# A change to a kernel

A Trainium2 kernel in raw Bass. Each change is traced through the code before it is run; then its result is given, and at the end why.

## The inputs

From the reference program:

~~~python
kernel_name = 'mk_dlrm_tower_d1_rec_r8_5a60a1'
~~~

The reference program's inputs, by name, type and shape:

~~~text
r_dense_proj: float32 [512, 128]
ids: int32 [512, 26]
tbl_0: float32 [1250, 128]
tbl_1: float32 [12500, 128]
tbl_2: float32 [1000, 128]
tbl_3: float32 [1000, 128]
tbl_4: float32 [1250, 128]
tbl_5: float32 [1250, 128]
tbl_6: float32 [1000, 128]
tbl_7: float32 [1000, 128]
tbl_8: float32 [1000, 128]
tbl_9: float32 [12500, 128]
tbl_10: float32 [125000, 128]
tbl_11: float32 [12500, 128]
tbl_12: float32 [1250, 128]
tbl_13: float32 [12500, 128]
tbl_14: float32 [12500, 128]
tbl_15: float32 [12500, 128]
tbl_16: float32 [1250, 128]
tbl_17: float32 [12500, 128]
tbl_18: float32 [12500, 128]
tbl_19: float32 [1000, 128]
tbl_20: float32 [1250, 128]
tbl_21: float32 [1000, 128]
tbl_22: float32 [1250, 128]
tbl_23: float32 [1000, 128]
tbl_24: float32 [1250, 128]
tbl_25: float32 [1000, 128]
W_top1: float32 [607, 512]
b_top1: float32 [512]
W_top2: float32 [512, 256]
b_top2: float32 [256]
W_top3: float32 [256, 1]
~~~

## The kernel

This version passes the check below.

~~~python
from contextlib import ExitStack
import concourse.bass as bass
from concourse import mybir
F32 = mybir.dt.float32
F32R = mybir.dt.float32r
I32 = mybir.dt.int32
ALU = mybir.AluOpType
ACT = mybir.ActivationFunctionType
P = 128
TILES = 4
D = 128
FEATURES = 26
VECS = FEATURES + 1
NPAIRS = VECS * (VECS - 1) // 2
S = 4
QUAD = P // S
GROUPS = P // S
UNIT = 8
UNITS = GROUPS // UNIT
GBANKS = 2
HID1, HID2 = 512, 256
HP = 125
ROUNDS = [[2], [3, 6], [7, 8], [19, 21], [23, 25], [0, 4], [5, 12]]
NK = [8, 8, 8, 8, 8, 10, 10]
NR = len(ROUNDS)
WIDE = 2
ONEHOT = [f for fs in ROUNDS for f in fs]
FIRST_OF = [sum(len(fs) for fs in ROUNDS[:r]) for r in range(NR)]
NH = len(ONEHOT)
MAXK = max(NK)
GATHERED = [f for f in range(FEATURES) if f not in ONEHOT]
BATCHES = [GATHERED[0:4], GATHERED[4:7], GATHERED[7:10], GATHERED[10:13]]
NB = len(BATCHES)
MAXB = max(len(b) for b in BATCHES)
PIECE = 2
PIECES = [(r, i) for r in range(NR) for i in range(NK[r] // PIECE)]
TSLOTS = 3
PSLOTS = 3
HOTS = PIECE * PSLOTS
GSLOTS = 6
FBANKS = 4
SLOT_OF = [0] + [f + 1 for f in GATHERED] + [f + 1 for f in ONEHOT]
FIRST_GATHERED = 1
FIRST_HOT = 1 + len(GATHERED)
HALF = VECS // 2
PAIR_COLS = HALF + 1
THIRDS = 3
THIRD = VECS // THIRDS
KROWS = THIRD * PAIR_COLS
def order_of_work():
    def gram(t, *units):
        return [("gram", t, u) for u in units]
    def batch(t, i):
        return [("batch", t, i)]
    def hot(r):
        return [("hot", r)]
    out = hot(0) + [("dense",)] + hot(1) + batch(0, 0) + batch(0, 1) + hot(2) + batch(0, 2) + batch(0, 3)
    out += hot(3) + batch(1, 0) + batch(1, 1) + hot(4) + batch(1, 2) + hot(5) + batch(1, 3) + batch(2, 0)
    out += hot(6) + batch(2, 1) + batch(2, 2) + gram(0, 0, 1, 2, 3)
    out += gram(1, 0) + batch(2, 3) + [("turn", 0)] + gram(1, 1) + [("l1", 0)] + gram(1, 2) + [("h1t", 0)]
    out += gram(1, 3) + [("l2", 0)] + gram(2, 0) + [("turn", 1)] + batch(3, 0) + gram(2, 1)
    out += [("l1", 1)] + gram(2, 2) + [("h1t", 1)] + batch(3, 1) + gram(2, 3) + [("l2", 1)] + batch(3, 2)
    out += [("turn", 2)] + batch(3, 3) + gram(3, 0) + [("l1", 2)] + gram(3, 1) + [("h1t", 2)] + gram(3, 2)
    out += [("l2", 2)] + gram(3, 3) + [("turn", 3), ("l1", 3), ("h1t", 3), ("l2", 3)]
    return out
STEPS = order_of_work()
FILLS = []
for step in STEPS:
    if step[0] == "hot":
        FILLS += [("fill", FIRST_OF[step[1]] + k) for k in range(len(ROUNDS[step[1]]))]
    elif step[0] in ("dense", "batch"):
        FILLS.append(step)
FILL_OF = {s: i for i, s in enumerate(FILLS)}
assert sorted(FILLS) == sorted([("dense",)] + [("fill", o) for o in range(NH)]
                               + [("batch", t, i) for t in range(TILES) for i in range(NB)])
LAST_FILL = [max(i for i, s in enumerate(FILLS) if s[0] != "batch" or s[1] == t) for t in range(TILES)]
BY_DVE = [s[0] == "batch" and i > FILL_OF["fill", NH - 1] for i, s in enumerate(FILLS)]
L2_BANK = FBANKS - 1
BANK_OF = [i % FBANKS if i <= FILL_OF["fill", NH - 1] else (i - FILL_OF["fill", NH - 1]) % (FBANKS - 1)
           for i in range(len(FILLS))]
FORMER = [max([j for j in range(i) if BANK_OF[j] == BANK_OF[i]], default=None) for i in range(len(FILLS))]
LAST_IN_L2 = max(i for i in range(len(FILLS)) if BANK_OF[i] == L2_BANK)
LANDS = [16 * sum(len(BATCHES[m % NB]) for m in range(n % GSLOTS, n + 1, GSLOTS)) for n in range(TILES * NB)]
def piece(r, i):
    return PIECES.index((r, i))
BC_LANDS = [16 * sum(len(ROUNDS[m]) for m in range(r % TSLOTS, r + 1, TSLOTS)) for r in range(NR)]
TABLE_LANDS = [2 * n for n in BC_LANDS]
def build(nc, ins, out):
    tables = [ins[f"tbl_{f}"] for f in range(FEATURES)]
    W1, W2 = ins["W_top1"], ins["W_top2"]
    assert all(tables[f].shape[0] == HP * NK[r] for r in range(NR) for f in ROUNDS[r])
    with ExitStack() as ctx:
        def sb(name, shape, dt):
            return ctx.enter_context(nc.sbuf_tensor(name, shape, dt))
        def sem(name):
            return ctx.enter_context(nc.semaphore(name))
        vec = sb("vec", [P, TILES, P, QUAD], F32)
        gathered = sb("gathered", [P, GSLOTS, MAXB, D], F32)
        dense = sb("dense", [P, TILES, D], F32)
        dense_t = sb("dense_t", [P, TILES, P], F32)
        ids_sb = sb("ids_sb", [P, TILES, FEATURES], I32)
        ident = sb("ident", [P, P], F32)
        row_id8_i = sb("row_id8_i", [P, 8], I32)
        row_id8 = sb("row_id8", [P, 8], F32)
        row_id10_i = sb("row_id10_i", [P, 10], I32)
        row_id10 = sb("row_id10", [P, 10], F32)
        tab_raw = sb("tab_raw", [P, TSLOTS, WIDE, MAXK * D], F32)
        ids_bc = sb("ids_bc", [P, TSLOTS, WIDE, TILES * P], I32)
        tab_hi = sb("tab_hi", [P, PSLOTS, WIDE, PIECE * D], F32R)
        tab_lo = sb("tab_lo", [P, PSLOTS, WIDE, PIECE * D], F32R)
        hot = sb("hot", [P, HOTS, WIDE, TILES * P], F32R)
        w1_raw = sb("w1_raw", [P, THIRDS, HID1], F32)
        w1_hi = sb("w1_hi", [P, THIRDS, HID1], F32R)
        w1_lo = sb("w1_lo", [P, THIRDS, HID1], F32R)
        w1_dense = sb("w1_dense", [P, HID1], F32)
        w1_second = sb("w1_second", [P, HID1], F32)
        w2_sb = sb("w2_sb", [P, 4, HID2], F32)
        b2_sb = sb("b2_sb", [1, HID2], F32)
        ones = sb("ones", [1, P], F32)
        ones_r = sb("ones_r", [1, P], F32R)
        b2_hi = sb("b2_hi", [1, HID2], F32R)
        b2_lo = sb("b2_lo", [1, HID2], F32R)
        w3_bc = sb("w3_bc", [P, HID2], F32)
        second = sb("second", [P, PAIR_COLS], I32)
        pairs = sb("pairs", [P, 2, PAIR_COLS, GROUPS], F32)
        by_sample = sb("by_sample", [P, 2, QUAD, PAIR_COLS], F32)
        turned_hi = sb("turned_hi", [P, 2, THIRDS, P], F32R)
        turned_lo = sb("turned_lo", [P, 2, THIRDS, P], F32R)
        h1 = sb("h1", [P, HID1], F32)
        h1t = sb("h1t", [P, 4, P], F32)
        y = sb("y", [P, TILES], F32)
        fill_ps = ctx.enter_context(nc.psum_tensor("fill_ps", [P, FBANKS, 512], F32))
        gram_ps = ctx.enter_context(nc.psum_tensor("gram_ps", [P, GBANKS, 512], F32))
        l1_ps = ctx.enter_context(nc.psum_tensor("l1_ps", [P, HID1], F32))
        turn_ps = ctx.enter_context(nc.psum_tensor("turn_ps", [P, 4, P], F32))
        l2_out = fill_ps[:, L2_BANK, 0:HID2]
        ids_landed = sem("ids_landed")
        dense_landed = sem("dense_landed")
        w1_landed = [sem(f"w1_landed{k}") for k in range(THIRDS)]
        dense_w1_landed = sem("dense_w1_landed")
        w2_landed = sem("w2_landed")
        w3_landed = sem("w3_landed")
        b2_landed = sem("b2_landed")
        second_landed = sem("second_landed")
        first_half_landed = sem("first_half_landed")
        table_landed = [sem(f"table_landed{i}") for i in range(TSLOTS)]
        bc_landed = [sem(f"bc_landed{i}") for i in range(TSLOTS)]
        batch_landed = [sem(f"batch_landed{i}") for i in range(GSLOTS)]
        ident_zeroed = sem("ident_zeroed")
        ident_made = sem("ident_made")
        row_ids_made = sem("row_ids_made")
        row_ids_cast = sem("row_ids_cast")
        pads_zeroed = sem("pads_zeroed")
        pairs_zeroed = sem("pairs_zeroed")
        bias_rows_set = sem("bias_rows_set")
        ones_set = sem("ones_set")
        tab_hi_made = sem("tab_hi_made")
        tab_lo_made = sem("tab_lo_made")
        hot_made = sem("hot_made")
        piece_used = sem("piece_used")
        fill_made = sem("fill_made")
        dense_turned = sem("dense_turned")
        fill_copied_act = sem("fill_copied_act")
        fill_copied_dve = sem("fill_copied_dve")
        gram_made = sem("gram_made")
        first_taken = sem("first_taken")
        second_taken = sem("second_taken")
        by_sample_made = sem("by_sample_made")
        turned = sem("turned")
        turned_hi_made = sem("turned_hi_made")
        turned_lo_made = sem("turned_lo_made")
        w1_summed = sem("w1_summed")
        w1_hi_made = sem("w1_hi_made")
        w1_lo_made = sem("w1_lo_made")
        b2_split = sem("b2_split")
        l1_made = sem("l1_made")
        h1_made = sem("h1_made")
        h1t_made = sem("h1t_made")
        h1t_copied = sem("h1t_copied")
        l2_made = sem("l2_made")
        y_made = sem("y_made")
        out_written = sem("out_written")
        def fill_copy(copy, step, bank):
            src = fill_ps[:, bank, :]
            if step[0] == "fill":
                return copy(vec[:, :, :, FIRST_HOT + step[1]].rearrange("p t (g s) -> p t g s", s=S),
                            src.rearrange("p (s g t) -> p t g s", t=TILES, s=S))
            if step[0] == "dense":
                return copy(vec[:, :, :, 0].rearrange("p t (g s) -> p t g s", s=S),
                            src.rearrange("p (t s g) -> p t g s", t=TILES, s=S))
            n = len(BATCHES[step[2]])
            first = FIRST_GATHERED + sum(len(b) for b in BATCHES[:step[2]])
            return copy(vec[:, step[1], :, first:first + n].rearrange("p (g s) n -> p n g s", s=S),
                        src[:, 0:n * P].rearrange("p (n s g) -> p n g s", n=n, s=S))
        def wait_copied(eng, i):
            n = sum(BY_DVE[:i + 1])
            eng.wait_ge(fill_copied_act, i + 1 - n)
            if n:
                eng.wait_ge(fill_copied_dve, n)
        def wait_piece_used(eng, c):
            r, i = PIECES[c]
            if i == NK[r] // PIECE - 1:
                eng.wait_ge(fill_made, FILL_OF["fill", FIRST_OF[r] + len(ROUNDS[r]) - 1] + 1)
            else:
                eng.wait_ge(piece_used, c + 1 - r)
        def gram_block(i, columns):
            return gram_ps[:, i % GBANKS, 0:UNIT * VECS].rearrange("p (g a) -> p a g", g=UNIT)[:, columns, :]
        def pair_block(t, u, columns):
            return pairs[:, t % 2, columns, UNIT * u:UNIT * (u + 1)]
        block = ctx.enter_context(nc.Block())
        @block.sync
        def _(sp):
            def load_tables(r):
                slot = r % TSLOTS
                if r >= TSLOTS:
                    sp.wait_ge(hot_made, PIECE * (piece(r - TSLOTS, 0) + NK[r - TSLOTS] // PIECE))
                for k, f in enumerate(ROUNDS[r]):
                    sp.dma_start(ids_bc[:, slot, k, :], ins["ids_t"][f:f + 1, :].to_broadcast([P, TILES * P])) \
                        .then_inc(bc_landed[slot], 16)
                if r >= TSLOTS:
                    sp.wait_ge(tab_lo_made, PIECE * (piece(r - TSLOTS, 0) + NK[r - TSLOTS] // PIECE))
                for k, f in enumerate(ROUNDS[r]):
                    src = tables[f].rearrange("(p k) d -> p (k d)", p=HP)
                    halves = [(0, NK[r] * D, table_landed[slot])]
                    if r == 0:
                        m = NK[0] // 2 * D
                        halves = [(0, m, first_half_landed), (m, 2 * m, table_landed[slot])]
                    for m, n, landed in halves:
                        for a, b in ((0, 112), (112, HP)):
                            sp.dma_start(tab_raw[a:b, slot, k, m:n], src[a:b, m:n]).then_inc(landed, 16)
            sp.dma_start(ids_sb[:], ins["ids"].rearrange("(q t) f -> q t f", t=TILES)).then_inc(ids_landed, 16)
            load_tables(0)
            load_tables(1)
            sp.dma_start(dense[:], ins["r_dense_proj"].rearrange("(q t) d -> q t d", t=TILES)) \
                .then_inc(dense_landed, 16)
            for r in range(2, NR):
                load_tables(r)
                if r == NR - 2:
                    for k in range(THIRDS):
                        sp.dma_start(w1_raw[:, k, :], ins["w1_pairs"][k]).then_inc(w1_landed[k], 16)
            sp.dma_start(w1_dense[:], W1[0:D, :]).then_inc(dense_w1_landed, 16)
            sp.dma_start(w1_second[:], W1[D + NPAIRS:D + NPAIRS + D, :]).then_inc(dense_w1_landed, 16)
            sp.dma_start(second[:], ins["second"]).then_inc(second_landed, 16)
            sp.dma_start(w2_sb[:], W2.rearrange("(k p) n -> p k n", p=P)).then_inc(w2_landed, 16)
            sp.dma_start(b2_sb[:], ins["b_top2"].rearrange("(a n) -> a n", a=1)).then_inc(b2_landed, 16)
            sp.dma_start(w3_bc[:], ins["W_top3"].rearrange("n o -> o n").to_broadcast([P, HID2])) \
                .then_inc(w3_landed, 16)
            sp.wait_ge(y_made, TILES)
            sp.dma_start(out.rearrange("(q t) o -> q (t o)", t=TILES), y[:]).then_inc(out_written, 16)
            sp.wait_ge(out_written, 16)
        @block.gpsimd
        def _(pool):
            nc.gpsimd.iota(row_id8_i[:], pattern=[[1, 8]], base=0, channel_multiplier=8).then_inc(row_ids_made, 1)
            nc.gpsimd.iota(row_id10_i[:], pattern=[[1, 10]], base=0, channel_multiplier=10) \
                .then_inc(row_ids_made, 1)
            nc.gpsimd.memset(ident[:], 0.0).then_inc(ident_zeroed, 1)
            pool.wait_ge(ident_zeroed, 1)
            nc.gpsimd.affine_select(out=ident[:], in_=ident[:], compare_op=ALU.not_equal, fill=1.0, base=0,
                                    pattern=[[-1, P]], channel_multiplier=1).then_inc(ident_made, 1)
            pool.wait_ge(ids_landed, 16)
            for t in range(TILES):
                for i in range(NB):
                    n = t * NB + i
                    if n >= GSLOTS:
                        pool.wait_ge(fill_made, FILL_OF["batch", (n - GSLOTS) // NB, (n - GSLOTS) % NB] + 1)
                    for j, f in enumerate(BATCHES[i]):
                        pool.indirect_dma_start(
                            out=gathered[:, n % GSLOTS, j, :], out_offset=None, in_=tables[f],
                            in_offset=bass.IndirectOffsetOnAxis(ap=ids_sb[:, t, f:f + 1], axis=0),
                        ).then_inc(batch_landed[n % GSLOTS], 16)
        @block.scalar
        def _(act):
            def split_piece(c):
                r, i = PIECES[c]
                if r == 0 and i == 0:
                    act.wait_ge(first_half_landed, 32)
                elif i == (NK[r] // PIECE // 2 if r == 0 else 0):
                    act.wait_ge(table_landed[r % TSLOTS], TABLE_LANDS[r])
                if c >= PSLOTS:
                    wait_piece_used(act, c - PSLOTS)
                n = len(ROUNDS[r])
                nc.scalar.copy(tab_hi[0:HP, c % PSLOTS, 0:n, :],
                               tab_raw[0:HP, r % TSLOTS, 0:n, PIECE * D * i:PIECE * D * (i + 1)]) \
                    .then_inc(tab_hi_made, 1)
            def copy_fill(i):
                act.wait_ge(fill_made, i + 1)
                if FILLS[i] == ("dense",):
                    nc.scalar.copy(dense_t[:], fill_ps[:, BANK_OF[i], :].rearrange("p (t q) -> p t q", t=TILES)) \
                        .then_inc(dense_turned, 1)
                fill_copy(nc.scalar.copy, FILLS[i], BANK_OF[i]).then_inc(fill_copied_act, 1)
            for c in range(PSLOTS):
                split_piece(c)
            for step in STEPS:
                kind = step[0]
                if kind == "hot":
                    r = step[1]
                    for i in range(NK[r] // PIECE - 1):
                        if piece(r, i) + PSLOTS < len(PIECES):
                            split_piece(piece(r, i) + PSLOTS)
                    for k in range(len(ROUNDS[r])):
                        copy_fill(FILL_OF["fill", FIRST_OF[r] + k])
                    if piece(r, NK[r] // PIECE - 1) + PSLOTS < len(PIECES):
                        split_piece(piece(r, NK[r] // PIECE - 1) + PSLOTS)
                    if r >= NR - THIRDS:
                        k = r - (NR - THIRDS)
                        act.wait_ge(w1_landed[k], 16)
                        nc.scalar.copy(w1_hi[:, k, :], w1_raw[:, k, :]).then_inc(w1_hi_made, 1)
                elif step in FILL_OF and not BY_DVE[FILL_OF[step]]:
                    copy_fill(FILL_OF[step])
                elif kind == "gram":
                    _, t, u = step
                    i = UNITS * t + u
                    act.wait_ge(gram_made, i + 1)
                    if i == 0:
                        act.wait_ge(pairs_zeroed, 1)
                    if t >= 2 and u == 0:
                        act.wait_ge(by_sample_made, t - 1)
                    nc.scalar.copy(pair_block(t, u, slice(0, PAIR_COLS)), gram_block(i, slice(HALF, VECS))) \
                        .then_inc(first_taken, 1)
                elif kind == "turn":
                    t = step[1]
                    act.wait_ge(turned, t + 1)
                    if t == 0:
                        act.wait_ge(bias_rows_set, 2)
                    if t >= 2:
                        act.wait_ge(l1_made, t - 1)
                    nc.scalar.copy(turned_hi[0:KROWS, t % 2, :, :], turn_ps[0:KROWS, 0:THIRDS, :]) \
                        .then_inc(turned_hi_made, 1)
                elif kind == "l1":
                    t = step[1]
                    act.wait_ge(l1_made, t + 1)
                    if t >= 1:
                        act.wait_ge(h1t_made, t)
                    nc.scalar.activation(h1[:], l1_ps[:], ACT.Relu).then_inc(h1_made, 1)
                elif kind == "h1t":
                    t = step[1]
                    act.wait_ge(h1t_made, t + 1)
                    if t >= 1:
                        act.wait_ge(l2_made, t)
                    nc.scalar.copy(h1t[:], turn_ps[:]).then_inc(h1t_copied, 1)
        @block.vector
        def _(dve):
            dve.wait_ge(row_ids_made, 2)
            nc.vector.tensor_copy(row_id8[:], row_id8_i[:]).then_inc(row_ids_cast, 1)
            nc.vector.tensor_copy(row_id10[:], row_id10_i[:]).then_inc(row_ids_cast, 1)
            nc.vector.memset(vec[:, :, :, VECS:QUAD], 0.0).then_inc(pads_zeroed, 1)
            dve.wait_ge(row_ids_cast, 2)
            for c, (r, i) in enumerate(PIECES):
                row_id, n, slot = row_id8 if NK[r] == 8 else row_id10, len(ROUNDS[r]), r % TSLOTS
                if i == 0:
                    dve.wait_ge(bc_landed[slot], BC_LANDS[r])
                if c >= PSLOTS:
                    wait_piece_used(dve, c - PSLOTS)
                for k in range(PIECE):
                    j = PIECE * i + k
                    nc.vector.tensor_scalar(hot[0:HP, (PIECE * c + k) % HOTS, 0:n, :], ids_bc[0:HP, slot, 0:n, :],
                                            row_id[0:HP, j:j + 1], None, ALU.is_equal).then_inc(hot_made, 1)
                    if k == 0:
                        dve.wait_ge(tab_hi_made, c + 1)
                    nc.vector.tensor_tensor(tab_lo[0:HP, c % PSLOTS, 0:n, k * D:(k + 1) * D],
                                            tab_raw[0:HP, slot, 0:n, j * D:(j + 1) * D],
                                            tab_hi[0:HP, c % PSLOTS, 0:n, k * D:(k + 1) * D].bitcast(F32),
                                            ALU.subtract).then_inc(tab_lo_made, 1)
            nc.vector.memset(pairs[:], 0.0).then_inc(pairs_zeroed, 1)
            nc.vector.memset(turned_hi[96:P, :, :, :].bitcast(F32), 1.0).then_inc(bias_rows_set, 1)
            nc.vector.memset(turned_lo[96:P, :, :, :].bitcast(F32), 0.0).then_inc(bias_rows_set, 1)
            nc.vector.memset(ones[:], 1.0).then_inc(ones_set, 1)
            dve.wait_ge(dense_w1_landed, 32)
            nc.vector.tensor_tensor(w1_dense[:], w1_dense[:], w1_second[:], ALU.add).then_inc(w1_summed, 1)
            dve.wait_ge(ones_set, 1)
            dve.wait_ge(b2_landed, 16)
            nc.vector.tensor_copy(ones_r[:], ones[:]).then_inc(b2_split, 1)
            nc.vector.tensor_copy(b2_hi[:], b2_sb[:]).then_inc(b2_split, 1)
            dve.wait_ge(b2_split, 2)
            nc.vector.tensor_tensor(b2_lo[:], b2_sb[:], b2_hi[:].bitcast(F32), ALU.subtract).then_inc(b2_split, 1)
            for k in range(THIRDS):
                dve.wait_ge(w1_hi_made, k + 1)
                nc.vector.tensor_tensor(w1_lo[:, k, :], w1_raw[:, k, :], w1_hi[:, k, :].bitcast(F32),
                                        ALU.subtract).then_inc(w1_lo_made, 1)
            dve.wait_ge(second_landed, 16)
            for step in STEPS:
                kind = step[0]
                if step in FILL_OF and BY_DVE[FILL_OF[step]]:
                    i = FILL_OF[step]
                    dve.wait_ge(fill_made, i + 1)
                    fill_copy(nc.vector.tensor_copy, step, BANK_OF[i]).then_inc(fill_copied_dve, 1)
                elif kind == "gram":
                    _, t, u = step
                    i = UNITS * t + u
                    dve.wait_ge(first_taken, i + 1)
                    nc.vector.copy_predicated(pair_block(t, u, slice(0, HALF)),
                                              second[:, 0:HALF].unsqueeze(2).to_broadcast([P, HALF, UNIT]),
                                              gram_block(i, slice(0, HALF))).then_inc(second_taken, 1)
                    if u == UNITS - 1:
                        dve.wait_ge(second_taken, i + 1)
                        if t >= 2:
                            dve.wait_ge(turned, t - 1)
                        nc.vector.transpose(by_sample[:, t % 2, :, :].rearrange("p n a -> p a n"),
                                            pairs[:, t % 2, :, :]) \
                            .then_inc(by_sample_made, 1)
                elif kind == "turn":
                    t = step[1]
                    dve.wait_ge(turned_hi_made, t + 1)
                    if t == 0:
                        dve.wait_ge(bias_rows_set, 2)
                    if t >= 2:
                        dve.wait_ge(l1_made, t - 1)
                    nc.vector.tensor_tensor(turned_lo[0:KROWS, t % 2, :, :], turn_ps[0:KROWS, 0:THIRDS, :],
                                            turned_hi[0:KROWS, t % 2, :, :].bitcast(F32), ALU.subtract) \
                        .then_inc(turned_lo_made, 1)
                elif kind == "l2":
                    t = step[1]
                    dve.wait_ge(l2_made, t + 1)
                    if t == 0:
                        dve.wait_ge(w3_landed, 16)
                    nc.vector.scalar_tensor_tensor(out=l2_out, in0=l2_out, scalar=0.0,
                                                   in1=w3_bc[:], op0=ALU.max, op1=ALU.mult,
                                                   accum_out=y[:, t:t + 1]).then_inc(y_made, 1)
        @block.tensor
        def _(pe):
            for step in STEPS:
                kind = step[0]
                if kind == "hot":
                    r = step[1]
                    n, fills = len(ROUNDS[r]), [FILL_OF["fill", FIRST_OF[r] + k] for k in range(len(ROUNDS[r]))]
                    for i in range(NK[r] // PIECE):
                        c, last_piece = piece(r, i), i == NK[r] // PIECE - 1
                        for f in range(n):
                            if i == 0 and FORMER[fills[f]] is not None:
                                wait_copied(pe, FORMER[fills[f]])
                            into = fill_ps[:, BANK_OF[fills[f]], :]
                            for k in range(PIECE):
                                if f == 0:
                                    pe.wait_ge(hot_made, PIECE * c + k + 1)
                                    pe.wait_ge(tab_lo_made, PIECE * c + k + 1)
                                first, last = i == 0 and k == 0, last_piece and k == PIECE - 1
                                one_hot = hot[0:HP, (PIECE * c + k) % HOTS, f, :]
                                nc.tensor.matmul(into, tab_hi[0:HP, c % PSLOTS, f, k * D:(k + 1) * D], one_hot,
                                                 start=first, stop=False)
                                used = nc.tensor.matmul(into, tab_lo[0:HP, c % PSLOTS, f, k * D:(k + 1) * D],
                                                        one_hot, start=False, stop=last)
                            if last_piece:
                                used.then_inc(fill_made, 1)
                            elif f == n - 1:
                                used.then_inc(piece_used, 1)
                elif kind in ("dense", "batch"):
                    i = FILL_OF[step]
                    into = fill_ps[:, BANK_OF[i], :]
                    if FORMER[i] is not None:
                        wait_copied(pe, FORMER[i])
                    if kind == "dense":
                        pe.wait_ge(ident_made, 1)
                        pe.wait_ge(dense_landed, 16)
                        vectors = [dense[:, t, :] for t in range(TILES)]
                    else:
                        n = step[1] * NB + step[2]
                        pe.wait_ge(batch_landed[n % GSLOTS], LANDS[n])
                        vectors = [gathered[:, n % GSLOTS, j, :] for j in range(len(BATCHES[step[2]]))]
                    for j, v in enumerate(vectors):
                        last = nc.tensor.transpose(into[:, j * P:(j + 1) * P], v, ident[:])
                    last.then_inc(fill_made, 1)
                elif kind == "gram":
                    _, t, u = step
                    i = UNITS * t + u
                    if i == 0:
                        pe.wait_ge(pads_zeroed, 1)
                    if u == 0:
                        wait_copied(pe, LAST_FILL[t])
                    if i >= GBANKS:
                        pe.wait_ge(second_taken, i - GBANKS + 1)
                    for g in range(UNIT):
                        for s in range(S):
                            own = vec[:, t, S * (UNIT * u + g) + s, :]
                            last = nc.tensor.matmul(
                                gram_ps[QUAD * s:QUAD * (s + 1), i % GBANKS, g * VECS:(g + 1) * VECS],
                                own, own[:, 0:VECS], start=True, stop=True)
                    last.then_inc(gram_made, 1)
                elif kind == "turn":
                    t = step[1]
                    pe.wait_ge(by_sample_made, t + 1)
                    if t >= 1:
                        pe.wait_ge(h1t_copied, t)
                    for k in range(THIRDS):
                        last = nc.tensor.transpose(turn_ps[0:KROWS, k, :],
                                                   by_sample[:, t % 2, THIRD * k:THIRD * (k + 1), :]
                                                   .rearrange("p n a -> p (n a)"), ident[:])
                    last.then_inc(turned, 1)
                elif kind == "l1":
                    t = step[1]
                    if t == 0:
                        pe.wait_ge(w1_summed, 1)
                        pe.wait_ge(dense_turned, 1)
                        pe.wait_ge(w1_hi_made, THIRDS)
                        pe.wait_ge(w1_lo_made, THIRDS)
                    else:
                        pe.wait_ge(h1_made, t)
                    nc.tensor.matmul(l1_ps[:], dense_t[:, t, :], w1_dense[:], start=True, stop=False)
                    pe.wait_ge(turned_hi_made, t + 1)
                    for k in range(THIRDS):
                        nc.tensor.matmul(l1_ps[:], turned_hi[:, t % 2, k, :], w1_hi[:, k, :], start=False, stop=False)
                        nc.tensor.matmul(l1_ps[:], turned_hi[:, t % 2, k, :], w1_lo[:, k, :], start=False, stop=False)
                    pe.wait_ge(turned_lo_made, t + 1)
                    for k in range(THIRDS):
                        last = nc.tensor.matmul(l1_ps[:], turned_lo[:, t % 2, k, :], w1_hi[:, k, :], start=False,
                                                stop=(k == THIRDS - 1))
                    last.then_inc(l1_made, 1)
                elif kind == "h1t":
                    t = step[1]
                    pe.wait_ge(h1_made, t + 1)
                    pe.wait_ge(turned_lo_made, t + 1)
                    for k in range(4):
                        last = nc.tensor.transpose(turn_ps[:, k, :], h1[:, k * P:(k + 1) * P], ident[:])
                    last.then_inc(h1t_made, 1)
                elif kind == "l2":
                    t = step[1]
                    if t == 0:
                        pe.wait_ge(b2_split, 3)
                        pe.wait_ge(w2_landed, 16)
                        wait_copied(pe, LAST_IN_L2)
                    else:
                        pe.wait_ge(y_made, t)
                    nc.tensor.matmul(l2_out, ones_r[:], b2_hi[:], start=True, stop=False)
                    nc.tensor.matmul(l2_out, ones_r[:], b2_lo[:], start=False, stop=False)
                    pe.wait_ge(h1t_copied, t + 1)
                    for k in range(4):
                        last = nc.tensor.matmul(l2_out, h1t[:, k, :], w2_sb[:, k, :],
                                                start=False, stop=(k == 3))
                    last.then_inc(l2_made, 1)
def takes_second(n, k):
    return k < HALF and k < n <= k + HALF
def second_columns(np):
    own = np.zeros((QUAD, PAIR_COLS), np.int32)
    for n in range(VECS):
        for k in range(PAIR_COLS):
            own[n, k] = takes_second(n, k)
    return np.tile(own, (S, 1))
def pair_rows(np, w1, b1):
    laid = np.zeros((THIRDS, P, w1.shape[1]), w1.dtype)
    row_of = {}
    for m in range(VECS):
        for n in range(m + 1, VECS):
            row_of[m, n] = D + len(row_of)
    for n in range(VECS):
        for k in range(PAIR_COLS):
            m = k if takes_second(n, k) else k + HALF
            if 1 <= (n - m) % VECS <= HALF:
                a, b = sorted((SLOT_OF[m], SLOT_OF[n]))
                laid[n // THIRD, PAIR_COLS * (n % THIRD) + k] = w1[row_of.pop((a, b))]
    assert not row_of
    laid[0, KROWS] = b1
    return laid
def kernel(**inputs):
    import numpy as np
    import concourse.bacc as bacc
    from concourse.bass_utils import run_bass_kernel_spmd as run
    nc = bacc.Bacc("TRN2", target_bir_lowering=False, num_devices=1)
    arrays, aps = {}, {}
    laid_out = {name: np.ascontiguousarray(a) for name, a in inputs.items()}
    laid_out["ids_t"] = np.ascontiguousarray(laid_out["ids"].T)
    laid_out["w1_pairs"] = pair_rows(np, laid_out["W_top1"], laid_out["b_top1"])
    laid_out["second"] = second_columns(np)
    for name, a in laid_out.items():
        arrays[f"in_{name}"] = a
        aps[name] = nc.dram_tensor(f"in_{name}", a.shape, mybir.dt.from_np(a.dtype), kind="ExternalInput").ap()
    out = nc.dram_tensor("out_y", (TILES * P, 1), F32, kind="ExternalOutput").ap()
    build(nc, aps, out)
    r = run(nc, [arrays], core_ids=[0])
    return r.results[0]["out_y"]
~~~

## The check

Each version is built for the chip and then run in the instruction-level simulator with its race detector on. The run must end, and the outputs must be finite and agree with the reference within bounds. A version can fail by a data race, a semaphore race, a deadlock, NaN or inf, wrong values, a read of memory that it has not written, or a refusal by the build. The simulator fills memory that was never written with NaN and refuses most reads of bytes that still belong to an earlier tile.

## Change 1, to the kernel above

~~~diff
--- before.py
+++ after.py
@@ -20,8 +20,8 @@
 GBANKS = 2
 HID1, HID2 = 512, 256
 HP = 125
-ROUNDS = [[2], [3, 6], [7, 8], [19, 21], [23, 25], [0, 4], [5, 12]]
-NK = [8, 8, 8, 8, 8, 10, 10]
+ROUNDS = [[2], [3], [6], [7, 8], [19, 21], [23, 25], [0, 4], [5, 12]]
+NK = [8, 8, 8, 8, 8, 8, 10, 10]
 NR = len(ROUNDS)
 WIDE = 2
 ONEHOT = [f for fs in ROUNDS for f in fs]
@@ -54,16 +54,19 @@
         return [("batch", t, i)]
     def hot(r):
         return [("hot", r)]
-    out = hot(0) + [("dense",)] + hot(1) + batch(0, 0) + batch(0, 1) + hot(2) + batch(0, 2) + batch(0, 3)
-    out += hot(3) + batch(1, 0) + batch(1, 1) + hot(4) + batch(1, 2) + hot(5) + batch(1, 3) + batch(2, 0)
-    out += hot(6) + batch(2, 1) + batch(2, 2) + gram(0, 0, 1, 2, 3)
-    out += gram(1, 0) + batch(2, 3) + [("turn", 0)] + gram(1, 1) + [("l1", 0)] + gram(1, 2) + [("h1t", 0)]
-    out += gram(1, 3) + [("l2", 0)] + gram(2, 0) + [("turn", 1)] + batch(3, 0) + gram(2, 1)
+    out = hot(0) + hot(1) + batch(0, 0) + hot(2) + [("dense",)] + batch(0, 1) + hot(3) + batch(0, 2) + batch(0, 3)
+    out += hot(4) + batch(1, 0) + hot(5) + batch(1, 1) + batch(1, 2) + hot(6) + batch(1, 3) + batch(2, 0)
+    out += hot(7) + batch(2, 1) + gram(0, 0, 1, 2, 3)
+    out += gram(1, 0) + batch(2, 2) + [("turn", 0)] + gram(1, 1) + [("l1", 0)] + gram(1, 2) + [("h1t", 0)]
+    out += batch(2, 3) + gram(1, 3) + [("l2", 0)] + gram(2, 0) + [("turn", 1)] + batch(3, 0) + gram(2, 1)
     out += [("l1", 1)] + gram(2, 2) + [("h1t", 1)] + batch(3, 1) + gram(2, 3) + [("l2", 1)] + batch(3, 2)
     out += [("turn", 2)] + batch(3, 3) + gram(3, 0) + [("l1", 2)] + gram(3, 1) + [("h1t", 2)] + gram(3, 2)
     out += [("l2", 2)] + gram(3, 3) + [("turn", 3), ("l1", 3), ("h1t", 3), ("l2", 3)]
     return out
 STEPS = order_of_work()
+AFTER_GRAM = {(2, 3, 0): 1, (2, 3, 1): 2, (2, 3, 2): 4, (3, 0, 0): 5, (3, 0, 1): 6, (3, 1, 0): 7, (3, 1, 2): 8,
+              (3, 2, 1): 10, (3, 3, 1): 11}
+AFTER_L1 = {(3, 0, 3): 1, (3, 2, 2): 2}
 FILLS = []
 for step in STEPS:
     if step[0] == "hot":
@@ -190,8 +193,8 @@
                             src.rearrange("p (t s g) -> p t g s", t=TILES, s=S))
             n = len(BATCHES[step[2]])
             first = FIRST_GATHERED + sum(len(b) for b in BATCHES[:step[2]])
-            return copy(vec[:, step[1], :, first:first + n].rearrange("p (g s) n -> p n g s", s=S),
-                        src[:, 0:n * P].rearrange("p (n s g) -> p n g s", n=n, s=S))
+            return copy(vec[:, step[1], :, first:first + n].rearrange("p (g s) n -> p g s n", s=S),
+                        src[:, 0:n * P].rearrange("p (n s g) -> p g s n", n=n, s=S))
         def wait_copied(eng, i):
             n = sum(BY_DVE[:i + 1])
             eng.wait_ge(fill_copied_act, i + 1 - n)
@@ -221,20 +224,16 @@
                     sp.wait_ge(tab_lo_made, PIECE * (piece(r - TSLOTS, 0) + NK[r - TSLOTS] // PIECE))
                 for k, f in enumerate(ROUNDS[r]):
                     src = tables[f].rearrange("(p k) d -> p (k d)", p=HP)
-                    halves = [(0, NK[r] * D, table_landed[slot])]
-                    if r == 0:
-                        m = NK[0] // 2 * D
-                        halves = [(0, m, first_half_landed), (m, 2 * m, table_landed[slot])]
-                    for m, n, landed in halves:
-                        for a, b in ((0, 112), (112, HP)):
-                            sp.dma_start(tab_raw[a:b, slot, k, m:n], src[a:b, m:n]).then_inc(landed, 16)
+                    first = NK[0] // 2 * D if r == 0 else 0
+                    for a, b in ((0, 112), (112, HP)):
+                        sp.dma_start(tab_raw[a:b, slot, k, first:NK[r] * D], src[a:b, first:]) \
+                            .then_inc(table_landed[slot], 16)
             sp.dma_start(ids_sb[:], ins["ids"].rearrange("(q t) f -> q t f", t=TILES)).then_inc(ids_landed, 16)
-            load_tables(0)
-            load_tables(1)
-            sp.dma_start(dense[:], ins["r_dense_proj"].rearrange("(q t) d -> q t d", t=TILES)) \
-                .then_inc(dense_landed, 16)
-            for r in range(2, NR):
+            for r in range(NR):
                 load_tables(r)
+                if r == TSLOTS - 1:
+                    sp.dma_start(dense[:], ins["r_dense_proj"].rearrange("(q t) d -> q t d", t=TILES)) \
+                        .then_inc(dense_landed, 16)
                 if r == NR - 2:
                     for k in range(THIRDS):
                         sp.dma_start(w1_raw[:, k, :], ins["w1_pairs"][k]).then_inc(w1_landed[k], 16)
@@ -264,12 +263,21 @@
                     if n >= GSLOTS:
                         pool.wait_ge(fill_made, FILL_OF["batch", (n - GSLOTS) // NB, (n - GSLOTS) % NB] + 1)
                     for j, f in enumerate(BATCHES[i]):
+                        if (t, i, j) in AFTER_GRAM:
+                            pool.wait_ge(gram_made, AFTER_GRAM[t, i, j])
+                        if (t, i, j) in AFTER_L1:
+                            pool.wait_ge(l1_made, AFTER_L1[t, i, j])
                         pool.indirect_dma_start(
                             out=gathered[:, n % GSLOTS, j, :], out_offset=None, in_=tables[f],
                             in_offset=bass.IndirectOffsetOnAxis(ap=ids_sb[:, t, f:f + 1], axis=0),
                         ).then_inc(batch_landed[n % GSLOTS], 16)
         @block.scalar
         def _(act):
+            half = NK[0] // 2 * D
+            for a, b in ((0, 112), (112, HP)):
+                act.dma_start(tab_raw[a:b, 0, 0, 0:half],
+                              tables[ONEHOT[0]].rearrange("(p k) d -> p (k d)", p=HP)[a:b, 0:half]) \
+                    .then_inc(first_half_landed, 16)
             def split_piece(c):
                 r, i = PIECES[c]
                 if r == 0 and i == 0:
~~~

### Trace

1. Hunks in order.
   - ROUNDS/NK: the `[3, 6]` round becomes `[3]` and `[6]`. NR goes from 7 to 8, and pieces, LANDS lists, slots and semaphore targets are recomputed.
   - STEPS: reordered. `dense` moves from after hot(0) to after hot(2), so batch(0,0) precedes it. batch(2,2) and batch(2,3) move later. AFTER_GRAM and AFTER_L1 are new.
   - fill_copy: the batch branch changes dimension order, on vec and fill_ps.
   - load_tables: round 0 loads only its second half on SP. The dense load follows load_tables(2).
   - Pool: extra waits on gram_made and l1_made before some gathers.
   - ACT: issues two DMAs for the first half of table 2 into tab_raw slot 0, incrementing first_half_landed.

2. Rounds. Six rounds of 4 pieces and two of 5 give 34 pieces. In `eng.wait_ge(piece_used, c + 1 - r)`, c=4 (round 1, i=0) gives 4: three non-last pieces of round 0 plus this one. For c=3 the last-piece branch waits on fill_made instead. ONEHOT keeps its order, so SLOT_OF and the column positions are unchanged. For slot 0, BC_LANDS is 16 (r=0), 48 (r=3, two tables), 80 (r=6), and TABLE_LANDS is 32, 96, 160. Each table issues two DMAs of 16, which agrees.

3. Can a later round's DMAs fill an earlier round's count on table_landed? load_tables(3) waits hot_made 2*4=8 and tab_lo_made 8. tab_lo for round 0 follows tab_hi, and ACT made piece 2's tab_hi only after `act.wait_ge(table_landed[r % TSLOTS], TABLE_LANDS[r])`. All round-0 DMAs have landed by then, so the count cannot be met early.

4. First half on ACT. half = 8//2*128 = 512, so columns 0:512 come through ACT, in two DMAs of 16, and split_piece(0) waits 32. Pieces 0 and 1 cover 0:512. Piece 2 starts at 512 and waits table_landed 32. SP writes 512:1024 from `src[a:b, first:]`, width 512. Shapes match, every byte has a writer, and the regions are disjoint. A plain DMA from ACT is HWDGE and allowed.

5. fill_copy. The destination becomes [P,32,4,n] with steps 128, 32, 1; the source has steps 1, 32, 128. Element (g,s,n) still pairs vec row 4g+s with column n*128+32s+g. It is the same mapping with three free dimensions, as before.

6. Fill indices: 0 fill0, 1 fill1, 2 batch(0,0), 3 fill2, 4 dense, 5 batch(0,1), 6-7 hot(3), 8-9 batches (0,2) and (0,3), 10-11 hot(4), 12 batch(1,0), 13-14 hot(5), 15-16 batches (1,1) and (1,2), 17-18 hot(6), 19-20 batches (1,3) and (2,0), 21-22 hot(7). Then batch(2,1) is 23 in bank 1 with FORMER 21; (2,2) is 24 in bank 2, FORMER 22; (2,3) is 25 in bank 0, FORMER 20. LAST_IN_L2 is 19. wait_copied takes each count from BY_DVE. ACT, DVE and PE all walk STEPS in the same order, so no bank is overwritten early.

7. Could the new Pool waits close a cycle? Grams number 1-4 (t=0), 5, 6, 7, 8 (t=1), and so on. batch(2,3) needs gram_made up to 4; on PE it follows gram 7. batch(3,0) needs 6 and l1_made 1; it follows gram 9 and l1 0. batch(3,1) needs 8 and follows gram 11. batch(3,2) needs 10 and l1_made 2; it follows gram 12 and l1 1. batch(3,3) needs 11. Every target lies earlier in PE's own order, and batches are gathered in step order. Both semaphores are raised by PE alone. No deadlock and no ambiguous increment.

8. w1. ACT waits w1_landed[0] at the end of hot(5). SP issues it after load_tables(6), which needs only round 3's hots and lows, finished long before. It closes.

9. The dense move. Its load needs only load_tables(0..2), which have no waits, and the PE step waits `dense_landed`. But that step also holds `pe.wait_ge(ident_made, 1)`. Which lines read ident? `nc.tensor.transpose(into[:, j * P:(j + 1) * P], v, ident[:])` serves both dense and batch, and the wait sits inside `if kind == "dense":`. Previously dense came before every batch on PE, so one wait covered all. Now PE runs hot(0), hot(1), batch(0,0), hot(2), dense. At batch(0,0), i=2 and FORMER is None, so the only wait is `pe.wait_ge(batch_landed[n % GSLOTS], LANDS[n])`, with n=0 and value 64.

10. Does something else order ident's writer before that read?
    - hot(0) and hot(1) on PE waited hot_made and tab_lo_made. DVE behind these waited `row_ids_made` 2, but both iotas come before the ident memset on Pool, so nothing about ident follows.
    - ACT's tab_hi path comes from DMAs on ACT and SP and carries nothing about ident from Pool.
    - batch_landed comes from Pool's indirect DMAs, issued after the affine_select. Between them Pool waits only `ids_landed`, raised by an SP DMA. Pool never waits ident_made.

11. Does Pool program order suffice? The GPSIMD page of the Trainium skill says consecutive Pool instructions are no barrier between the Q7 cores: a core starts the next instruction while others may still write the previous output, and completion gates only what waits on the instruction's semaphore. The DMA page adds that a pair of Q7 cores generates SWDGE descriptors. So the gather can be issued, and land, while another core's share of affine_select is formally incomplete. The kernel itself puts `pool.wait_ge(ident_zeroed, 1)` between two Pool instructions for this reason. The path affine_select → gather → batch_landed → PE has an issue link, not a completion link.

12. So affine_select's write of ident and the four transposes of batch(0,0) as readers are unordered. The gathers take microseconds, so ident's values would in practice be ready and the numbers right; the fault is the missing order. hot(2) adds no link, and the later dense wait covers only batch(0,1) onward.

13. Weighing: rounds, loads, copies, banks and Pool waits all close. What remains is the unordered ident access at batch(0,0), present on every schedule as a missing edge, which a race detector should report. The doubt is whether the detector treats Pool's queue order as completion before the DMA. The forecast is a data race on ident.

Verdict before the run: it fails with a data race (chance of passing: 10 in 100).

### Result

The version failed with a data race.

~~~text
RaceCondition: Single-core race (core 0)
READ(ident) without proper synchronization with prior op WRITE(ident) which is Pool instruction #9, but this READ is only synchronized with Pool instructions through #8.
Prior Instruction I-121 :  PL TensorScalarAffineSelect out=[dt.float32@ident_set:[[128, 128], [1, 128]]] in=[R[Pool_val_1065353216_122], dt.float32@ident_set:[[128, 128], [1, 128]]] base=0 pattern=[[-1, 128]] channel_multiplier=1 compare_op=AluOpType.not_equal fill_value=nan  update:S[ident_made]++1
Current Instruction I-879 :  PE Matmult wait:S[batch_landed0]>=64 out=[dt.float32@fill_ps_set+1024:[[2048, 128], [1, 128]]] in=[dt.float32@ident_set:[[128, 128], [1, 128]], dt.float32@gathered_set:[[3072, 128], [1, 128]]] start_tensor_calc=True stop_tensor_calc=True is_transpose=True tile_size=(128, 128) tile_position=(0, 0) 
~~~

## Trying a fix

Steps 9 to 12 found this fault: I-121 is the `affine_select`, Pool instruction #9, and I-879 is the first transpose of batch(0,0), waiting only `batch_landed0` >= 64. The repair puts the `ident_made` wait before whichever transpose comes first, so it leaves the dense branch.

~~~diff
--- before.py
+++ after.py
@@ -457,6 +457,6 @@
                     if FORMER[i] is not None:
                         wait_copied(pe, FORMER[i])
+                    pe.wait_ge(ident_made, 1)
                     if kind == "dense":
-                        pe.wait_ge(ident_made, 1)
                         pe.wait_ge(dense_landed, 16)
                         vectors = [dense[:, t, :] for t in range(TILES)]
~~~

Every dense or batch step now waits for `ident_made` before its transposes, and the turn and h1t transposes come later on PE. Pool raises that semaphore once, before its gathers and without waiting for PE, so the repeated wait for 1 cannot deadlock. The remaining risk is a second fault hidden behind this one, in slot counts or bank reuse after the reordering; the recount of both closes. Chance of passing: 90 in 100.

The patched version passed the check.

The pass confirms that the missing wait was the fault; the patched version was not run on a chip. The patch cures it: the first dense or batch step on PE now waits for `ident_made`, and the repeats in later steps find the count already met. hot(0) and hot(1) stay free of the wait, and no part of the change is given up. A Pool wait on `ident_made` before the gathers is another place, which no run tested.

## Why change 1 failed

What decides the case is that a gather issued later on Pool, with no Pool wait for `ident_made` before it, does not show the checker that the earlier Pool compute write has completed; the GPSIMD page of the Trainium skill says of Pool instructions that completion gates what waits on the instruction's semaphore and does not hold back the next Pool instruction. Before the change the dense step preceded every batch on PE, so its single wait covered all later transposes. Whether a stale read would occur on a chip is not run.

The trace in hindsight. The forecast before the run rested on the real cause, and steps 9 to 11 decided it.

One slip, harmless. Step 11 says that the kernel waits on `ident_zeroed` "for this reason". The memset and the `affine_select` both cover all of ident from partition 0, so each Q7 core reads in the second only the partitions that it wrote in the first. The hazard between different cores does not arise there, and that wait is no evidence for it. The finding rests on the missing wait for `ident_made`, not on this remark.

These numbers recount correctly: 34 pieces, FORMER 21, 22 and 20, LAST_IN_L2 19, LANDS[0] 64, gram targets 4, 6, 8, 10 and 11.

Step 12's "in practice be ready" is a guess about timing, not run. The result settles step 13's doubt: the checker does not take Pool's queue order as completion of the affine_select. The pass of the patched version, with only this wait moved, agrees with the closures of steps 6 and 7.

To carry over. When steps on an engine are reordered, list every wait held in one branch that silently protects a constant read by other branches, and check that it, or another wait, still orders the write before the first reader. A gather issued later on Pool does not show that an earlier Pool compute write has completed.
